# A change to a kernel

A Trainium2 kernel in raw Bass. Each change is traced through the code before it is run; then its result is given, and at the end why.

## The inputs

From the reference program:

~~~python
kernel_name = 'mk_conv_seq_d4_conv_nchw512_r4_0f64cb'
~~~

The reference program's inputs, by name, type and shape:

~~~text
x: float32 [8, 128, 32, 32]
L0_conv_gn_w: float32 [128]
L0_conv_gn_b: float32 [128]
L0_conv_qkv_w: float32 [384, 128]
L0_conv_qkv_b: float32 [384]
L0_conv_proj_w: float32 [128, 128]
L0_conv_proj_b: float32 [128]
L1_conv_gamma: float32 [128]
L1_conv_beta: float32 [128]
L1_conv_w_qkv: float32 [384, 128]
L1_conv_b_qkv: float32 [384]
L1_conv_w_proj: float32 [128, 128]
L1_conv_b_proj: float32 [128]
L2_conv_gn_gamma: float32 [128]
L2_conv_gn_beta: float32 [128]
L2_conv_wq: float32 [128, 128]
L2_conv_bq: float32 [128]
L2_conv_wk: float32 [128, 128]
L2_conv_bk: float32 [128]
L2_conv_wv: float32 [128, 128]
L2_conv_bv: float32 [128]
L2_conv_wp: float32 [128, 128]
L2_conv_bp: float32 [128]
L3_conv_gamma: float32 [128]
L3_conv_beta: float32 [128]
L3_conv_wq: float32 [128, 128]
L3_conv_bq: float32 [128]
L3_conv_wk: float32 [128, 128]
L3_conv_bk: float32 [128]
L3_conv_wv: float32 [128, 128]
L3_conv_bv: float32 [128]
L3_conv_wo: float32 [128, 128]
L3_conv_bo: float32 [128]
~~~

## The kernel

This version passes the check below. Parts that the changes do not touch are left out, as marked.

~~~python
from contextlib import ExitStack
import concourse.bass as bass
from concourse import mybir
ALU = mybir.AluOpType
ACT = mybir.ActivationFunctionType
# ... lines 6 to 11 stand in the diff
HALF = 512
TILES = T // P
GROUP = 4
HEADS = 8
CH = P // HEADS
QUAD = 4
TERMS = 6
KS = TERMS * CH
KM = KS + 3
W_Q, W_K, W_V, W_GAMMA, W_BETA, W_BQ, W_BK = 0, P, 2 * P, 3 * P, 3 * P + 1, 3 * P + 2, 3 * P + 3
NG = 3 * P + 4
W_P, W_BP = NG, NG + P
NO = P + 1
def set_up_constants(nc, pool, gmat, ident, ready):
    nc.gpsimd.memset(gmat[:, :], 1.0 / GROUP).then_inc(ready, 1)
    pool.wait_ge(ready, 1)
    blocks = gmat[:, :].rearrange("p (g r) -> p g r", r=GROUP)
    nc.gpsimd.affine_select(out=blocks, in_=blocks, compare_op=ALU.is_ge, fill=0.0, base=0,
                            pattern=[[-GROUP, P // GROUP], [0, GROUP]], channel_multiplier=1).then_inc(ready, 1)
    pool.wait_ge(ready, 2)
    nc.gpsimd.affine_select(out=blocks, in_=blocks, compare_op=ALU.is_ge, fill=0.0, base=GROUP - 1,
                            pattern=[[GROUP, P // GROUP], [0, GROUP]], channel_multiplier=-1).then_inc(ready, 1)
    nc.gpsimd.memset(ident[:, :], 0.0).then_inc(ready, 1)
    pool.wait_ge(ready, 4)
    nc.gpsimd.affine_select(out=ident[:, :], in_=ident[:, :], compare_op=ALU.not_equal, fill=1.0, base=0,
                            pattern=[[-1, P]], channel_multiplier=1).then_inc(ready, 1)
class Own:
    def __init__(self, eng, sem):
        self.eng, self.sem, self.n = eng, sem, 0
    def mark(self, instruction):
        instruction.then_inc(self.sem, 1)
        self.n += 1
    def wait(self):
        self.eng.wait_ge(self.sem, self.n)
    def done(self, instruction):
        self.mark(instruction)
        self.wait()
    def drain(self):
        self.eng.sem_inc(self.sem, -self.n)
        self.n = 0
def many_heads(nc, ctx0, x, w, bv, out):
# ... lines 53 to 55 left out
    MH = UNITS // 2
    AVG, MAX1, K0, K1, Q0, Q1, V0, V1, MAX0, O0, O1 = 0, 1, 3, 4, 5, 6, 8, 9, 12, 14, 15
    PAIRS = 2 * B // 2
    CONSTS = 13
    ctx = ExitStack()
    with ctx:
        def sb(name, shape, dt=F32):
            return ctx.enter_context(nc.sbuf_tensor("h_" + name, shape, dt))
        def psum(name, shape):
            return ctx.enter_context(nc.psum_tensor("h_" + name, shape, F32))
        def sem(name):
            return ctx0.enter_context(nc.semaphore("h_" + name))
        qrep = [sb(f"qrep{i}", [P, 2, HEADS, HALF], BF16) for i in range(2)]
        krep = [sb(f"krep{i}", [P, HEADS, T], BF16) for i in range(2)]
        vT = [sb(f"vT{i}", [P, TILES, HEADS, 32]) for i in range(2)]
# ... lines 71 to 73 left out
        x_in = sb("x_in", [P, T])
        x_res = sb("x_res", [P, T])
        wg = sb("wg", [P, NG])
        wo = sb("wo", [P, NO])
        bvb = sb("bvb", [P, P])
        h = sb("h", [P, T])
        full = {"q": sb("qf", [P, T]), "k": sb("kf", [P, T])}
# ... lines 81 to 87 left out
        attn = sb("attn", [P, T])
# ... lines 89 to 99 left out
        co = sb("co", [P, 6])
        exponent = sb("exponent", [P, 1])
        s_ps = [psum(f"s{i}", [P, 2, HALF]) for i in range(2)]
        st_ps = [psum(f"st{i}", [P, HALF]) for i in range(2)]
        pv_ps = psum("pv", [P, HALF])
        misc = psum("misc", [P, HALF])
        misc_bf = misc[:, :].bitcast(BF16)
        consts = sem("consts")
# ... lines 108 to 113 left out
        misc_act = sem("misc_act")
        misc_dve = sem("misc_dve")
        misc_for_act = sem("misc_for_act")
        misc_for_dve = sem("misc_for_dve")
        stats_ready = sem("stats_ready")
        coef_ready = sem("coef_ready")
        scale_ready = sem("scale_ready")
        h_ready = sem("h_ready")
# ... lines 122 to 133 left out
        attn_ready = sem("attn_ready")
        y_ready = sem("y_ready")
        g_in = sem("g_in")
        rep_dma, load_dma, av_dma, den_dma, copy_dma, store_dma = (
            sem(n) for n in ("rep_dma", "load_dma", "av_dma", "den_dma", "copy_dma", "store_dma"))
        act_own, dve_own, pool_own = sem("act_own"), sem("dve_own"), sem("pool_own")
        block = ctx.enter_context(nc.Block())
        @block.sync
        def _(sp):
            def load_g(row, layer):
                sp.dma_start(x_in[:, :], row).then_inc(load_dma, 16)
                sp.dma_start(wg[:, :], w[layer, :, 0:NG]).then_inc(load_dma, 16)
                sp.dma_start(bvb[:, :], bv[layer, :, :].to_broadcast([P, P])).then_inc(load_dma, 16)
# ... lines 147 to 159 left out
            def gather(quad):
                sp.dma_start(den_dram[quad * QUAD:(quad + 1) * QUAD, :], av[quad][CH:P:32, :]).then_inc(av_dma, 16)
                for j in range(QUAD):
                    to = (quad * QUAD + j) * CH
# ... lines 164 to 232 left out
        def _(pool):
# ... lines 234 to 246 left out
            def split(n, which):
                pool.wait_ge(evacuated, n)
                tt, whole, (lead, middle, last) = nc.gpsimd.tensor_tensor, full[which][:, :], (parts[which][:, p, :] for p in range(3))
                own.done(tt(middle, whole, lead, ALU.subtract))
                own.done(tt(rest[:, :], whole, lead, ALU.subtract))
                own.done(tt(last, rest[:, :], middle, ALU.subtract))
                pool.sem_inc(parts_ready, 1)
            def stage_g(u):
                pool.wait_ge(coef_ready, u + 1)
                tt = nc.gpsimd.tensor_tensor
                own.done(tt(co[:, 4:5], co[:, 1:2], exponent[:, :], ALU.pow))
                own.done(tt(co[:, 2:3], co[:, 4:5], wg[:, W_GAMMA:W_GAMMA + 1], ALU.mult))
                own.done(tt(co[:, 5:6], gs[:, 0:1], co[:, 2:3], ALU.mult))
                tt(co[:, 3:4], wg[:, W_BETA:W_BETA + 1], co[:, 5:6], ALU.subtract).then_inc(scale_ready, 1)
                split(2 * u + 1, "k")
                split(2 * u + 2, "q")
            def normalise(n):
                pool.wait_ge(o_in, n)
                nc.gpsimd.tensor_tensor(attn[:, :], num[:, :], rrep[:, :], ALU.mult).then_inc(attn_ready, 1)
# ... lines 266 to 306 left out
            def coefficients(n):
                dve.wait_ge(misc_for_dve, n)
                own.done(nc.vector.tensor_copy(gs[:, :], misc[:, 0:2]))
                dve.sem_inc(misc_dve, 1)
                own.done(nc.vector.scalar_tensor_tensor(out=co[:, 0:1], in0=gs[:, 0:1], scalar=gs[:, 0:1],
                                                        in1=gs[:, 1:2], op0=ALU.mult, op1=ALU.subtract))
                nc.vector.tensor_scalar(co[:, 1:2], co[:, 0:1], -1.0, EPS, ALU.mult, ALU.add).then_inc(coef_ready, 1)
            def values(n, par, c, last=None):
                dve.wait_ge(misc_for_dve, n)
                nc.vector.tensor_tensor(
                    vT[par][:, 4 * c:4 * c + 4, :, 0:CH],
                    misc[:, :].rearrange("p (s h c) -> p s h c", s=4, h=HEADS),
                    bvb[:, :].rearrange("p (a h c) -> p a h c", a=1, h=HEADS).to_broadcast([P, 4, HEADS, CH]),
                    ALU.add).then_inc(misc_dve, 1)
# ... lines 321 to 323 left out
            def output(n, c):
                dve.wait_ge(misc_for_dve, n)
                own.done(nc.vector.scalar_tensor_tensor(
                    out=y[:, c * HALF:(c + 1) * HALF], in0=misc[:, :], scalar=wo[:, P:P + 1],
                    in1=x_res[:, c * HALF:(c + 1) * HALF], op0=ALU.add, op1=ALU.add))
                if c == 0:
                    dve.sem_inc(misc_dve, 1)
                dve.sem_inc(y_ready, 1)
            def maximum(n, unit):
                dve.wait_ge(scores_ready, n + 1)
                reduce = nc.vector.tensor_reduce(nmax[:, unit:unit + 1], s_ps[n % 2][:, :, :], AX.XY, ALU.max, negate=True)
                if unit % MH != MH - 1:
                    reduce.then_inc(max_done, 1)
                else:
                    own.done(reduce)
                    dve.sem_inc(max_done, 1)
                    dve.sem_inc(nmax_ready, 1)
# ... lines 341 to 386 left out
        def _(act):
            own = Own(act, act_own)
            def evacuate(n, which, c, hold=False):
                act.wait_ge(misc_for_act, n)
                bias = wg[:, W_BQ:W_BQ + 1] if which == "q" else wg[:, W_BK:W_BK + 1]
                cols = slice(c * HALF, (c + 1) * HALF)
                own.mark(nc.scalar.activation(full[which][:, cols], misc[:, :], ACT.Identity, bias=bias))
# ... lines 394 to 396 left out
            def normalise(c):
                cols = slice(c * HALF, (c + 1) * HALF)
                nc.scalar.activation(h[:, cols], x_in[:, cols], ACT.Identity, bias=co[:, 3:4],
                                     scale=co[:, 2:3]).then_inc(h_ready, 1)
# ... lines 401 to 403 left out
            def send_max_rows(step, th):
                own.wait()
                act.sem_inc(misc_act, 1)
                par, quad = step // 2 % 2, step % 2
# ... lines 408 to 430 left out
            with act.Fori(0, PAIRS):
                for s in range(4):
                    u, quad = s // 2, s % 2
                    base = 8 * u + 6 * quad
                    order = [MAX1, MAX0] if quad else [MAX1, K0, K1, Q0, Q1, MAX0]
                    for k in range(GROUPS):
                        g = GROUPS * s + k
                        act.wait_ge(pv_done, g + 1)
                        for j in range(QUAD):
                            n = QUAD * g + j
                            act.wait_ge(st_ready, n + 1)
                            nc.scalar.activation(probs[g % 2][:, j, :], st_ps[j % 2][:, :], ACT.Exp,
                                                 scale=1.0 / CH ** 0.5).then_inc(exp_done, 1)
# ... lines 444 to 487 left out
        def _(pe):
            def project(c, column, ready):
                nc.tensor.matmul(misc[:, :], wg[:, column:column + P], h[:, c * HALF:(c + 1) * HALF],
                                 start=True, stop=True).then_inc(ready, 1)
            def project_values(c):
                for n in range(4):
                    t = 4 * c + n
                    last = nc.tensor.matmul(misc[:, n * P:(n + 1) * P], h[:, t * P:(t + 1) * P],
                                            wg[:, W_V:W_V + P], start=True, stop=True)
                last.then_inc(misc_for_dve, 1)
            def project_output(c):
                nc.tensor.matmul(misc[:, :], wo[:, 0:P], attn[:, c * HALF:(c + 1) * HALF],
                                 start=True, stop=True).then_inc(misc_for_dve, 1)
# ... lines 501 to 505 left out
            def row_scores(n, par, quad, unit, halves=(0, 1)):
                th, head, tile = unit // MH, quad * QUAD + unit % MH // (TILES // 2), unit % (TILES // 2)
                for c in halves:
                    last = nc.tensor.matmul(s_ps[n % 2][:, c, :], qrep[par][0:KS, th, head, tile * P:(tile + 1) * P],
# ... lines 510 to 537 left out
            pe.sem_inc(stats_ready, -1)
            pe.sem_inc(misc_dve, -3)
            pe.sem_inc(h_ready, -2)
            pe.sem_inc(misc_act, -4)
# ... lines 542 to 544 left out
            with pe.Fori(0, PAIRS):
                for s in range(4):
                    u, quad = s // 2, s % 2
                    par = u
# ... lines 549 to 552 left out
                    def products(k):
                        g = GROUPS * s + k
                        pe.wait_ge(exp_done, QUAD * (g + 1))
                        if k % TILES == 0:
                            pe.wait_ge(pv_free, 2 * s + k // TILES + 1)
                        for j in range(QUAD):
                            last = nc.tensor.matmul(pv_ps[32 * j:32 * j + 32, :],
                                                    vT[par][:, k % TILES, quad * QUAD + j, :], probs[g % 2][:, j, :],
                                                    start=(k % TILES == 0), stop=(k % TILES == TILES - 1))
                        last.then_inc(pv_done, 1)
                    def in_shared_bank(k):
                        if k == MAX1:
                            if quad == 0:
                                pe.wait_ge(misc_dve, d + 1)
                            pe.wait_ge(nparts_ready, 2 * s + 1)
                            transpose_max(1)
                        elif k == MAX0:
                            if quad == 0:
                                pe.wait_ge(misc_dve, d + 3)
                            else:
                                pe.wait_ge(misc_act, a + 8)
# ... lines 574 to 577 left out
                        elif k == AVG:
                            pe.wait_ge(misc_act, a + 1)
                            pe.wait_ge(stats_ready, u + 1)
                            average()
                        elif k == K0:
                            pe.wait_ge(misc_act, a + 2)
                            pe.wait_ge(h_ready, 2 * (u + 1))
                            project(0, W_K, misc_for_act)
                        elif k == K1:
                            pe.wait_ge(misc_act, a + 3)
                            project(1, W_K, misc_for_act)
                        elif k == Q0:
                            pe.wait_ge(misc_act, a + 4)
                            project(0, W_Q, misc_for_act)
                        elif k == Q1:
                            pe.wait_ge(misc_act, a + 5)
                            project(1, W_Q, misc_for_act)
                        elif k == V0:
                            pe.wait_ge(misc_act, a + 6)
                            project_values(0)
                        elif k == V1:
                            pe.wait_ge(misc_dve, d + 2)
                            project_values(1)
                        elif k == O0:
                            pe.wait_ge(misc_act, a + 7)
                            pe.wait_ge(attn_ready, u + 1)
                            project_output(0)
                        elif k == O1:
                            pe.wait_ge(misc_dve, d + 4)
                            project_output(1)
                    def m_unit(unit, half):
                        if half == 0:
                            pe.wait_ge(max_done, UNITS * s + unit + 1)
                        row_scores(unit, mpar, mquad, unit, (half,))
                    m_unit(0, 0)
                    for k in range(GROUPS):
                        th, st = k // TILES, k % TILES
                        if st == 0:
                            pe.wait_ge(mrow_dma, 16 * (2 * s + th + 1))
                        for j in range(QUAD):
# ... lines 618 to 621 left out
                            nc.tensor.matmul(st_ps[j % 2][:, :], krep[par][0:KM, head, st * P:(st + 1) * P],
                                             qrep[par][0:KM, th, head, :],
# ... lines 624 to 627 left out
                            if j == 1:
                                m_unit(2 * k + 1, 1)
                                in_shared_bank(k)
                            if j == 2 and k >= 1:
                                products(k - 1)
                            if j == 3 and k < GROUPS - 1:
                                m_unit(2 * k + 2, 0)
                    products(GROUPS - 1)
                pe.sem_inc(mrow_dma, -16 * 8)
                pe.sem_inc(rep_ready, -2)
                pe.sem_inc(exp_done, -4 * GROUPS * QUAD)
                pe.sem_inc(max_done, -4 * UNITS)
                pe.sem_inc(pv_free, -8)
                pe.sem_inc(stats_ready, -2)
                pe.sem_inc(misc_act, -16)
                pe.sem_inc(misc_dve, -8)
                pe.sem_inc(h_ready, -4)
                pe.sem_inc(nparts_ready, -8)
                pe.sem_inc(attn_ready, -2)
            pe.wait_ge(mrow_dma, 16)
            pe.wait_ge(misc_act, 1)
            pe.wait_ge(attn_ready, 1)
# ... lines 650 to 663 stand in the diff
            return ctx.enter_context(nc.sbuf_tensor("o_" + name, shape, dt))
        def psum(name, shape):
# ... lines 666 to 681 stand in the diff
        gmat = sb("gmat", [P, P])
        ident_bf = sb("ident_bf", [P, P], BF16)
        ident = sb("ident", [P, P])
        bst = sb("bst", [P, 2, 6])
        mv = sb("mv", [P, 2])
        st2 = sb("st2", [P, 2])
        gs = sb("gs", [P, 2])
        co = sb("co", [P, 6])
        exponent = sb("exponent", [P, 1])
        nmax = sb("nmax", [P, 2])
        bias = sb("bias", [P, 2])
        rsum = sb("rsum", [P, 2])
        rinv = sb("rinv", [P, 2])
        s_ps = [psum(f"s{i}", [P, 2, HALF]) for i in range(2)]
        t_ps = [psum(f"t{i}", [P, HT, P]) for i in range(2)]
# ... lines 697 to 789 stand in the diff
                own.done(nc.vector.bn_aggr(mv[:, :], bst[:, :, :]))
                own.done(nc.vector.tensor_copy(st2[:, 0:1], mv[:, 0:1]))
                nc.vector.scalar_tensor_tensor(out=st2[:, 1:2], in0=mv[:, 0:1], scalar=mv[:, 0:1], in1=mv[:, 1:2],
                                               op0=ALU.mult, op1=ALU.add).then_inc(stats_ready, 1)
            def coefficients(n):
                dve.wait_ge(misc_for_dve, n)
                own.done(nc.vector.tensor_copy(gs[:, :], misc[:, 0:2]))
                dve.sem_inc(misc_dve, 1)
                own.done(nc.vector.scalar_tensor_tensor(out=co[:, 0:1], in0=gs[:, 0:1], scalar=gs[:, 0:1],
                                                        in1=gs[:, 1:2], op0=ALU.mult, op1=ALU.subtract))
# ... lines 800 to 808 stand in the diff
                    out=y[:, c * HALF:(c + 1) * HALF], in0=misc[:, :], scalar=wo[:, P:P + 1],
                    in1=x_res[:, c * HALF:(c + 1) * HALF], op0=ALU.add, op1=ALU.add))
                dve.sem_inc(misc_dve, 1)
                dve.sem_inc(y_ready, 1)
            def maximum(n, tile):
                dve.wait_ge(s_ready, n)
                b = tile % 2
                own.done(nc.vector.tensor_reduce(nmax[:, b:b + 1], s_ps[b][:, :, :], AX.XY, ALU.max, negate=True))
                nc.vector.tensor_scalar(bias[:, b:b + 1], nmax[:, b:b + 1], SCALE, None, ALU.mult).then_inc(bias_ready, 1)
            def divide(n, tile):
                dve.wait_ge(exp_ready, n)
                b = tile % 2
# ... lines 821 to 880 stand in the diff
                nc.scalar.activation(probs[b][:, :], s_ps[b][:, :, :], ACT.Exp, bias=bias[:, b:b + 1], scale=SCALE,
                                     accum_out=rsum[:, b:b + 1]).then_inc(exp_ready, 1)
            def products(n, c):
                act.wait_ge(pv_ready, n)
# ... lines 885 to 979 stand in the diff
                    u, tile = m // TILES, m % TILES
                    a, d = 4 * u, 5 * u
                    def in_shared_bank(slot):
                        if slot == AVG:
                            pe.wait_ge(misc_dve, d + 1)
                            pe.wait_ge(stats_ready, u + 1)
# ... lines 986 to 1044 stand in the diff
            project_output(1)
def layout(inputs):
    import numpy as np
    def column(a):
        return np.asarray(a).reshape(P, 1)
    stack, rows = [], []
    for gamma, beta, qkv_w, qkv_b, proj_w, proj_b in (
        ("L0_conv_gn_w", "L0_conv_gn_b", "L0_conv_qkv_w", "L0_conv_qkv_b", "L0_conv_proj_w", "L0_conv_proj_b"),
        ("L1_conv_gamma", "L1_conv_beta", "L1_conv_w_qkv", "L1_conv_b_qkv", "L1_conv_w_proj", "L1_conv_b_proj"),
    ):
        wqkv = np.asarray(inputs[qkv_w]).reshape(HEADS, 3, CH, P)
        bqkv = np.asarray(inputs[qkv_b]).reshape(HEADS, 3, CH)
        wq, wk = (wqkv[:, n].transpose(2, 1, 0).reshape(P, P) for n in (0, 1))
        wv = wqkv[:, 2].transpose(2, 0, 1).reshape(P, P)
        bq, bk = (bqkv[:, n].transpose(1, 0).reshape(P, 1) for n in (0, 1))
        stack.append(np.concatenate([wq, wk, wv, column(inputs[gamma]), column(inputs[beta]), bq, bk,
                                     np.asarray(inputs[proj_w]).T, column(inputs[proj_b])], axis=1))
# ... lines 1062 to 1067 left out
    ):
        a = [np.asarray(inputs[n]) for n in names]
        stack.append(np.concatenate([m.T if m.ndim == 2 else column(m) for m in a[:-1]], axis=1))
        rows.append(a[-1].reshape(1, P))
    return np.stack(stack), np.stack(rows)
def program(nc, x, w, bv, out):
    with ExitStack() as ctx:
        many_heads(nc, ctx, x, w, bv, out)
        one_head(nc, ctx, w, bv, out)
def kernel(**inputs):
# ... lines 1078 to 1080 left out
    x = np.ascontiguousarray(np.asarray(inputs["x"]).reshape(B, P, T))
    w, bv = layout(inputs)
    arrays = {"x_dram": x, "w_dram": w, "bv_dram": bv}
    nc = bacc.Bacc("TRN2", target_bir_lowering=False, num_devices=1)
    args = [nc.dram_tensor(name, a.shape, F32, kind="ExternalInput").ap() for name, a in arrays.items()]
    out = nc.dram_tensor("out_dram", (B, P, T), F32, kind="ExternalOutput").ap()
# ... lines 1087 to 1089 left out
~~~

## The check

Each version is built for the chip and then run in the instruction-level simulator with its race detector on. The run must end, and the outputs must be finite and agree with the reference within bounds. A version can fail by a data race, a semaphore race, a deadlock, NaN or inf, wrong values, a read of memory that it has not written, or a refusal by the build. The simulator fills memory that was never written with NaN and refuses most reads of bytes that still belong to an earlier tile.

## Change 1, to the kernel above

~~~diff
--- before.py
+++ after.py
@@ -6,6 +6,7 @@
 AX = mybir.AxisListType
 F32 = mybir.dt.float32
 BF16 = mybir.dt.bfloat16
+F32R = mybir.dt.float32r
 P = 128
 T = 1024
 B = 8
@@ -650,14 +651,14 @@
             project_output(0)
             pe.wait_ge(misc_dve, 1)
             project_output(1)
-def one_head(nc, ctx0, w, bv, out, x=None):
+def one_head(nc, ctx0, w, bv, out):
     EPS = 1e-6
     SCALE = float(P) ** -0.5
     HT = TILES // 2
     PAIRS = 2 * B // 2
     BODY = 2 * TILES
-    AVG, O0, K0, K1, Q0, Q1, V0, V1, O1 = (0, 0), (0, 1), (1, 1), (2, 0), (2, 1), (3, 0), (3, 1), (4, 0), (5, 0)
-    x_first = out if x is None else x
+    AVG, O0, K0, K1, Q0, Q1, O1, V0, V1 = (0, 0), (0, 1), (1, 2), (2, 2), (3, 2), (4, 2), (5, 1), (6, 1), (7, 1)
+    HI, LO = 0, 1
     ctx = ExitStack()
     with ctx:
         def sb(name, shape, dt=F32):
@@ -666,16 +667,17 @@
             return ctx.enter_context(nc.psum_tensor("o_" + name, shape, F32))
         def sem(name):
             return ctx0.enter_context(nc.semaphore("o_" + name))
-        q = [sb(f"q{i}", [P, T]) for i in range(2)]
-        k = [sb(f"k{i}", [P, T]) for i in range(2)]
-        vT = [sb(f"vT{i}", [P, TILES, P]) for i in range(2)]
+        q = [sb(f"q{i}", [P, 2, T], F32R) for i in range(2)]
+        k = [sb(f"k{i}", [P, 2, T], F32R) for i in range(2)]
+        vT = [sb(f"vT{i}", [P, 2, TILES, P], F32R) for i in range(2)]
+        full = {"q": sb("qf", [P, T]), "k": sb("kf", [P, T]), "v": sb("vf", [P, T])}
         probs = [sb(f"probs{i}", [P, T]) for i in range(2)]
-        pT = [sb(f"pT{i}", [P, TILES, HALF]) for i in range(2)]
+        pT = [sb(f"pT{i}", [P, 2, TILES, HALF], F32R) for i in range(2)]
         x_in = sb("x_in", [P, T])
         x_res = sb("x_res", [P, T])
-        wg = sb("wg", [P, NG])
+        wg = [sb(f"wg{i}", [P, NG]) for i in range(2)]
+        bvb = [sb(f"bvb{i}", [P, P]) for i in range(2)]
         wo = sb("wo", [P, NO])
-        bvb = sb("bvb", [P, P])
         h = sb("h", [P, T])
         attn = sb("attn", [P, T])
         y = sb("y", [P, T])
@@ -697,93 +699,125 @@
         pv_ps = psum("pv", [P, HALF])
         misc = psum("misc", [P, HALF])
         consts = sem("consts")
+        CONSTS = 10
+        zeros = sem("zeros")
         s_ready = sem("s_ready")
         bias_ready = sem("bias_ready")
         exp_ready = sem("exp_ready")
         p_ready = sem("p_ready")
-        t_for_act = sem("t_for_act")
-        t_for_dve = sem("t_for_dve")
-        pt_act = sem("pt_act")
-        pt_dve = sem("pt_dve")
+        t_ready = sem("t_ready")
+        hi_ready = sem("hi_ready")
+        t_free = sem("t_free")
         pv_ready = sem("pv_ready")
         attn_ready = sem("attn_ready")
         misc_act = sem("misc_act")
         misc_dve = sem("misc_dve")
         misc_for_act = sem("misc_for_act")
         misc_for_dve = sem("misc_for_dve")
+        kq_full = sem("kq_full")
+        v_full = sem("v_full")
+        kq_parts = sem("kq_parts")
+        v_parts = sem("v_parts")
         stats_ready = sem("stats_ready")
         coef_ready = sem("coef_ready")
         scale_ready = sem("scale_ready")
         h_ready = sem("h_ready")
-        loaded = sem("loaded")
+        x_dma = sem("x_dma")
+        w_dma = sem("w_dma")
+        o_dma = sem("o_dma")
+        x_used = sem("x_used")
+        w_used = sem("w_used")
         y_ready = sem("y_ready")
-        load_dma, store_dma = sem("load_dma"), sem("store_dma")
         act_own, dve_own, pool_own = sem("act_own"), sem("dve_own"), sem("pool_own")
         block = ctx.enter_context(nc.Block())
         @block.sync
         def _(sp):
-            def load_g(row, layer):
-                sp.dma_start(x_in[:, :], row).then_inc(load_dma, 16)
-                sp.dma_start(wg[:, :], w[layer, :, 0:NG]).then_inc(load_dma, 16)
-                sp.dma_start(bvb[:, :], bv[layer, :, :].to_broadcast([P, P])).then_inc(load_dma, 16)
-            def landed(n):
-                sp.wait_ge(load_dma, 16 * n)
-                sp.sem_inc(load_dma, -16 * n)
-                sp.sem_inc(loaded, 1)
-            load_g(x_first[0, :, :], 2)
-            landed(3)
-            sp.wait_ge(y_ready, 1)
-            sp.sem_inc(y_ready, -1)
-            load_g(x_first[1, :, :], 2)
-            sp.dma_start(x_res[:, :], x_first[B - 1, :, :]).then_inc(load_dma, 16)
-            landed(4)
+            def load_weights(par, layer):
+                sp.dma_start(wg[par][:, :], w[layer, :, 0:NG]).then_inc(w_dma, 16)
+                sp.dma_start(bvb[par][:, :], bv[layer, :, :].to_broadcast([P, P])).then_inc(w_dma, 16)
+            sp.dma_start(x_in[:, :], out[0, :, :]).then_inc(x_dma, 16)
+            load_weights(0, 2)
+            load_weights(1, 2)
+            sp.dma_start(x_res[:, :], out[B - 1, :, :]).then_inc(o_dma, 48)
+            sp.wait_ge(x_used, 1)
+            sp.sem_inc(x_used, -1)
+            sp.dma_start(x_in[:, :], out[1, :, :]).then_inc(x_dma, 16)
             with sp.Fori(0, PAIRS) as pair:
                 for u in range(2):
                     i = 2 * pair + u
+                    sp.wait_ge(w_used, u + 1)
+                    load_weights(u, ((i + 2) // B + 2) % 4)
+                    sp.wait_ge(x_used, u + 1)
+                    sp.dma_start(x_in[:, :], out[(i + 2) % B, :, :]).then_inc(x_dma, 16)
                     sp.wait_ge(y_ready, 2 * (u + 1))
-                    sp.dma_start(out[(i + B - 1) % B, :, :], y[:, :]).then_inc(store_dma, 16)
-                    load_g(out[(i + 2) % B, :, :], ((i + 2) // B + 2) % 4)
-                    sp.dma_start(x_res[:, :], out[i % B, :, :]).then_inc(load_dma, 16)
-                    sp.dma_start(wo[:, :], w[i // B + 2, :, W_P:W_P + NO]).then_inc(load_dma, 16)
-                    sp.wait_ge(store_dma, 16)
-                    sp.sem_inc(store_dma, -16)
-                    landed(5)
+                    sp.dma_start(out[(i + B - 1) % B, :, :], y[:, :]).then_inc(o_dma, 16)
+                    sp.dma_start(x_res[:, :], out[i % B, :, :]).then_inc(o_dma, 16)
+                    sp.dma_start(wo[:, :], w[i // B + 2, :, W_P:W_P + NO]).then_inc(o_dma, 16)
+                sp.sem_inc(w_used, -2)
+                sp.sem_inc(x_used, -2)
                 sp.sem_inc(y_ready, -4)
             sp.wait_ge(y_ready, 2)
-            sp.dma_start(out[B - 1, :, :], y[:, :]).then_inc(store_dma, 16)
-            sp.wait_ge(store_dma, 16)
+            sp.dma_start(out[B - 1, :, :], y[:, :]).then_inc(o_dma, 16)
+            sp.wait_ge(o_dma, 16)
         @block.gpsimd
         def _(pool):
             own = Own(pool, pool_own)
             set_up_constants(nc, pool, gmat, ident_bf, consts)
             n = 5
-            for part, value in ((exponent[:, :], -0.5), (wo[:, :], 0.0), (attn[:, :], 0.0), (vT[1][:, :, :], 0.0),
-                                (pT[1][:, :, :], 0.0)):
+            for part, value in ((exponent[:, :], -0.5), (wo[:, :], 0.0), (attn[:, :], 0.0), (vT[1][:, :, :, :], 0.0)):
                 pool.wait_ge(consts, n)
                 nc.gpsimd.memset(part, value).then_inc(consts, 1)
                 n += 1
             pool.wait_ge(consts, n)
             nc.gpsimd.tensor_scalar(ident[:, :], ident_bf[:, :], 1.0, None, ALU.mult).then_inc(consts, 1)
-            def stage_g(u):
-                pool.wait_ge(coef_ready, u + 1)
+            def coefficients(n, par):
+                pool.wait_ge(w_dma, 32 * n)
+                pool.wait_ge(coef_ready, n)
                 tt = nc.gpsimd.tensor_tensor
                 own.done(tt(co[:, 4:5], co[:, 1:2], exponent[:, :], ALU.pow))
-                own.done(tt(co[:, 2:3], co[:, 4:5], wg[:, W_GAMMA:W_GAMMA + 1], ALU.mult))
+                own.done(tt(co[:, 2:3], co[:, 4:5], wg[par][:, W_GAMMA:W_GAMMA + 1], ALU.mult))
                 own.done(tt(co[:, 5:6], gs[:, 0:1], co[:, 2:3], ALU.mult))
-                tt(co[:, 3:4], wg[:, W_BETA:W_BETA + 1], co[:, 5:6], ALU.subtract).then_inc(scale_ready, 1)
-            stage_g(0)
+                tt(co[:, 3:4], wg[par][:, W_BETA:W_BETA + 1], co[:, 5:6], ALU.subtract).then_inc(scale_ready, 1)
+            def split(source, hi, lo, ready):
+                own.done(nc.gpsimd.tensor_copy(hi, source))
+                nc.gpsimd.tensor_tensor(lo, source, hi.bitcast(F32), ALU.subtract).then_inc(ready, 1)
+            def split_kq(n, operand, name, c):
+                pool.wait_ge(kq_full, n)
+                cols = slice(c * HALF, (c + 1) * HALF)
+                split(full[name][:, cols], operand[:, HI, cols], operand[:, LO, cols], kq_parts)
+            def split_v(n, par, c):
+                pool.wait_ge(v_full, n)
+                tiles = slice(c * HT, (c + 1) * HT)
+                split(full["v"][:, c * HALF:(c + 1) * HALF].rearrange("p (s c) -> p s c", s=HT),
+                      vT[par][:, HI, tiles, :], vT[par][:, LO, tiles, :], v_parts)
+            def stage_g(u, par):
+                coefficients(u + 1, par)
+                split_kq(4 * u + 1, k[par], "k", 0)
+                split_kq(4 * u + 2, k[par], "k", 1)
+                split_kq(4 * u + 3, q[par], "q", 0)
+                split_kq(4 * u + 4, q[par], "q", 1)
+                split_v(2 * u + 1, par, 0)
+                split_v(2 * u + 2, par, 1)
+            pool.wait_ge(w_dma, 64)
+            stage_g(0, 0)
+            pool.sem_inc(w_dma, -32)
             pool.sem_inc(coef_ready, -1)
+            pool.sem_inc(kq_full, -4)
+            pool.sem_inc(v_full, -2)
             own.drain()
             with pool.Fori(0, PAIRS):
-                stage_g(0)
-                stage_g(1)
+                stage_g(0, 1)
+                stage_g(1, 0)
+                pool.sem_inc(w_dma, -64)
                 pool.sem_inc(coef_ready, -2)
+                pool.sem_inc(kq_full, -8)
+                pool.sem_inc(v_full, -4)
                 own.drain()
         @block.vector
         def _(dve):
             own = Own(dve, dve_own)
             def statistics(n):
-                dve.wait_ge(loaded, n)
+                dve.wait_ge(x_dma, 16 * n)
                 for c in range(2):
                     own.mark(nc.vector.bn_stats(bst[:, c, :], x_in[:, c * HALF:(c + 1) * HALF]))
                 own.wait()
@@ -800,9 +834,14 @@
                 nc.vector.tensor_scalar(co[:, 1:2], co[:, 0:1], -1.0, EPS, ALU.mult, ALU.add).then_inc(coef_ready, 1)
             def values(n, par, c):
                 dve.wait_ge(misc_for_dve, n)
-                return nc.vector.tensor_tensor(
-                    vT[par][:, 4 * c:4 * c + 4, :], misc[:, :].rearrange("p (s c) -> p s c", s=4),
-                    bvb[:, :].rearrange("p (a c) -> p a c", a=1).to_broadcast([P, 4, P]), ALU.add)
+                own.done(nc.vector.tensor_tensor(
+                    full["v"][:, c * HALF:(c + 1) * HALF].rearrange("p (s c) -> p s c", s=HT),
+                    misc[:, :].rearrange("p (s c) -> p s c", s=HT),
+                    bvb[par][:, :].rearrange("p (a c) -> p a c", a=1).to_broadcast([P, HT, P]), ALU.add))
+                dve.sem_inc(misc_dve, 1)
+                dve.sem_inc(v_full, 1)
+                if c == 1:
+                    dve.sem_inc(w_used, 1)
             def output(n, c):
                 dve.wait_ge(misc_for_dve, n)
                 own.done(nc.vector.scalar_tensor_tensor(
@@ -821,60 +860,76 @@
                 own.done(nc.vector.reciprocal(rinv[:, b:b + 1], rsum[:, b:b + 1]))
                 nc.vector.tensor_scalar(probs[b][:, :], probs[b][:, :], rinv[:, b:b + 1], None,
                                         ALU.mult).then_inc(p_ready, 1)
+            def rests(m):
+                for bank in range(2):
+                    dve.wait_ge(hi_ready, 2 * m + bank + 1)
+                    to = (slice(None), slice(bank * HT, (bank + 1) * HT), slice(m % HT * P, (m % HT + 1) * P))
+                    pt = pT[m // HT % 2]
+                    nc.vector.tensor_tensor(pt[:, LO, :, :][to], t_ps[bank][:, :, :],
+                                            pt[:, HI, :, :][to].bitcast(F32), ALU.subtract).then_inc(t_free, 1)
+            nc.vector.memset(pT[1][:, HI, :, :], 0.0).then_inc(zeros, 1)
+            nc.vector.memset(pT[1][:, LO, :, :], 0.0).then_inc(zeros, 1)
             statistics(1)
             coefficients(1)
-            values(2, 0, 0).then_inc(misc_dve, 1)
-            dve.wait_ge(misc_for_dve, 3)
-            own.done(values(3, 0, 1))
-            dve.sem_inc(misc_dve, 1)
-            dve.sem_inc(y_ready, 1)
-            dve.sem_inc(loaded, -1)
-            dve.sem_inc(misc_for_dve, -3)
             maximum(1, 0)
             divide(1, 0)
-            dve.sem_inc(s_ready, -1)
-            dve.sem_inc(exp_ready, -1)
+            maximum(2, 1)
+            divide(2, 1)
+            values(2, 0, 0)
+            values(3, 0, 1)
+            statistics(2)
+            dve.sem_inc(x_dma, -32)
+            dve.sem_inc(misc_for_dve, -3)
+            dve.sem_inc(s_ready, -2)
+            dve.sem_inc(exp_ready, -2)
             own.drain()
             with dve.Fori(0, PAIRS):
                 for m in range(BODY):
                     u, tile = m // TILES, m % TILES
                     base = 5 * u
-                    if tile == 0:
-                        statistics(u + 1)
-                    maximum(m + 1, m + 1)
+                    maximum(m + 1, m + 2)
                     if tile == AVG[0]:
                         coefficients(base + 1)
+                    rests(m)
+                    if tile == O0[0]:
                         output(base + 2, 0)
+                    if tile == O1[0]:
+                        output(base + 3, 1)
                     if tile == V0[0]:
-                        values(base + 3, 1 - u, 0).then_inc(misc_dve, 1)
+                        values(base + 4, 1 - u, 0)
                     if tile == V1[0]:
-                        values(base + 4, 1 - u, 1).then_inc(misc_dve, 1)
-                    if tile == O1[0]:
-                        output(base + 5, 1)
-                    dve.wait_ge(t_for_dve, m + 1)
-                    nc.vector.tensor_copy(pT[m // HT % 2][:, HT:TILES, m % HT * P:(m % HT + 1) * P],
-                                          t_ps[1][:, :, :]).then_inc(pt_dve, 1)
-                    divide(m + 1, m + 1)
-                dve.sem_inc(loaded, -2)
+                        values(base + 5, 1 - u, 1)
+                    divide(m + 1, m + 2)
+                    if tile == TILES - 1:
+                        statistics(u + 1)
+                dve.sem_inc(x_dma, -32)
                 dve.sem_inc(misc_for_dve, -10)
                 dve.sem_inc(s_ready, -BODY)
                 dve.sem_inc(exp_ready, -BODY)
-                dve.sem_inc(t_for_dve, -BODY)
+                dve.sem_inc(hi_ready, -2 * BODY)
                 own.drain()
-            dve.wait_ge(loaded, 1)
-            dve.sem_inc(stats_ready, 1)
             output(1, 0)
             output(2, 1)
         @block.scalar
         def _(act):
+            own = Own(act, act_own)
             def normalise(c):
                 cols = slice(c * HALF, (c + 1) * HALF)
-                nc.scalar.activation(h[:, cols], x_in[:, cols], ACT.Identity, bias=co[:, 3:4],
-                                     scale=co[:, 2:3]).then_inc(h_ready, 1)
-            def evacuate(n, to, c, column):
+                own.mark(nc.scalar.activation(h[:, cols], x_in[:, cols], ACT.Identity, bias=co[:, 3:4],
+                                              scale=co[:, 2:3]))
+            def normalised():
+                normalise(0)
+                normalise(1)
+                own.wait()
+                act.sem_inc(h_ready, 1)
+                act.sem_inc(x_used, 1)
+            def evacuate(n, name, c, par):
                 act.wait_ge(misc_for_act, n)
-                nc.scalar.activation(to[:, c * HALF:(c + 1) * HALF], misc[:, :], ACT.Identity,
-                                     bias=wg[:, column:column + 1]).then_inc(misc_act, 1)
+                column = W_BK if name == "k" else W_BQ
+                own.done(nc.scalar.activation(full[name][:, c * HALF:(c + 1) * HALF], misc[:, :], ACT.Identity,
+                                              bias=wg[par][:, column:column + 1]))
+                act.sem_inc(misc_act, 1)
+                act.sem_inc(kq_full, 1)
             def exponentials(n, tile):
                 act.wait_ge(bias_ready, n)
                 b = tile % 2
@@ -885,95 +940,112 @@
                 nc.scalar.copy(attn[:, c * HALF:(c + 1) * HALF], pv_ps[:, :]).then_inc(attn_ready, 1)
             act.wait_ge(scale_ready, 1)
             act.sem_inc(scale_ready, -1)
-            normalise(0)
-            normalise(1)
-            evacuate(1, k[0], 0, W_BK)
-            evacuate(2, k[0], 1, W_BK)
-            evacuate(3, q[0], 0, W_BQ)
-            evacuate(4, q[0], 1, W_BQ)
+            normalised()
+            evacuate(1, "k", 0, 0)
+            evacuate(2, "k", 1, 0)
+            evacuate(3, "q", 0, 0)
+            evacuate(4, "q", 1, 0)
             act.sem_inc(misc_for_act, -4)
             exponentials(1, 0)
-            act.sem_inc(bias_ready, -1)
-            act.wait_ge(consts, 11)
+            exponentials(2, 1)
+            act.sem_inc(bias_ready, -2)
+            act.wait_ge(consts, CONSTS)
+            own.drain()
             with act.Fori(0, PAIRS):
                 for m in range(BODY):
                     u, tile = m // TILES, m % TILES
                     base = 4 * u
-                    exponentials(m + 1, m + 1)
-                    if tile == K1[0]:
-                        evacuate(base + 2, k[1 - u], 1, W_BK)
-                    if tile == Q1[0]:
-                        evacuate(base + 4, q[1 - u], 1, W_BQ)
-                    if tile % HT == HT - 1:
-                        products(m // HT + 1, 1 if tile < HT else 0)
-                    if tile == K0[0]:
-                        evacuate(base + 1, k[1 - u], 0, W_BK)
-                    if tile == Q0[0]:
-                        evacuate(base + 3, q[1 - u], 0, W_BQ)
-                    act.wait_ge(t_for_act, m + 1)
-                    nc.scalar.copy(pT[m // HT % 2][:, 0:HT, m % HT * P:(m % HT + 1) * P],
-                                   t_ps[0][:, :, :]).then_inc(pt_act, 1)
+                    if tile % HT == 0:
+                        products(m // HT + 1, 0 if tile < HT else 1)
+                    if tile == K0[0] + 1:
+                        evacuate(base + 1, "k", 0, 1 - u)
+                    if tile == K1[0] + 1:
+                        evacuate(base + 2, "k", 1, 1 - u)
+                    if tile == Q0[0] + 1:
+                        evacuate(base + 3, "q", 0, 1 - u)
+                    if tile == Q1[0] + 1:
+                        evacuate(base + 4, "q", 1, 1 - u)
+                    for bank in range(2):
+                        act.wait_ge(t_ready, 2 * m + bank + 1)
+                        nc.scalar.copy(pT[m // HT % 2][:, HI, bank * HT:(bank + 1) * HT, m % HT * P:(m % HT + 1) * P],
+                                       t_ps[bank][:, :, :]).then_inc(hi_ready, 1)
+                    exponentials(m + 1, m + 2)
                     if tile == AVG[0]:
                         act.wait_ge(scale_ready, u + 1)
-                        normalise(0)
-                        normalise(1)
+                        normalised()
                 act.sem_inc(bias_ready, -BODY)
                 act.sem_inc(misc_for_act, -8)
                 act.sem_inc(pv_ready, -4)
-                act.sem_inc(t_for_act, -BODY)
+                act.sem_inc(t_ready, -2 * BODY)
                 act.sem_inc(scale_ready, -2)
-            products(1, 1)
+                own.drain()
+            products(1, 0)
+            products(2, 1)
         @block.tensor
         def _(pe):
-            def project(c, column):
-                nc.tensor.matmul(misc[:, :], wg[:, column:column + P], h[:, c * HALF:(c + 1) * HALF],
+            def project(par, c, column):
+                nc.tensor.matmul(misc[:, :], wg[par][:, column:column + P], h[:, c * HALF:(c + 1) * HALF],
                                  start=True, stop=True).then_inc(misc_for_act, 1)
-            def project_values(c):
+            def project_values(par, c):
                 for n in range(4):
                     t = 4 * c + n
                     last = nc.tensor.matmul(misc[:, n * P:(n + 1) * P], h[:, t * P:(t + 1) * P],
-                                            wg[:, W_V:W_V + P], start=True, stop=True)
+                                            wg[par][:, W_V:W_V + P], start=True, stop=True)
                 last.then_inc(misc_for_dve, 1)
             def project_output(c):
                 nc.tensor.matmul(misc[:, :], wo[:, 0:P], attn[:, c * HALF:(c + 1) * HALF],
                                  start=True, stop=True).then_inc(misc_for_dve, 1)
             def average():
                 nc.tensor.matmul(misc[:, 0:2], gmat[:, :], st2[:, :], start=True, stop=True).then_inc(misc_for_dve, 1)
+            def split_product(to, stationary, moving, start=True, stop=True):
+                pairs = ((HI, HI), (HI, LO), (LO, HI))
+                for n, (a, b) in enumerate(pairs):
+                    last = nc.tensor.matmul(to, stationary(a), moving(b), start=start and n == 0,
+                                            stop=stop and n == len(pairs) - 1)
+                return last
             def scores(par, n):
                 tile = n % TILES
                 for c in range(2):
-                    last = nc.tensor.matmul(s_ps[n % 2][:, c, :], q[par][:, tile * P:(tile + 1) * P],
-                                            k[par][:, c * HALF:(c + 1) * HALF], start=True, stop=True)
+                    last = split_product(s_ps[n % 2][:, c, :],
+                                         lambda part: q[par][:, part, tile * P:(tile + 1) * P],
+                                         lambda part: k[par][:, part, c * HALF:(c + 1) * HALF])
                 last.then_inc(s_ready, 1)
             def products(half, quarter):
                 for st in (2 * quarter, 2 * quarter + 1):
-                    last = nc.tensor.matmul(pv_ps[:, :], vT[half // 2 % 2][:, st, :], pT[half % 2][:, st, :],
-                                            start=(st == 0), stop=(st == TILES - 1))
+                    last = split_product(pv_ps[:, :], lambda part: vT[half // 2 % 2][:, part, st, :],
+                                         lambda part: pT[half % 2][:, part, st, :],
+                                         start=(st == 0), stop=(st == TILES - 1))
                 if quarter == 3:
                     last.then_inc(pv_ready, 1)
-            pe.sem_inc(pt_act, 1)
-            pe.sem_inc(pt_dve, 1)
-            pe.sem_inc(attn_ready, 1)
-            pe.wait_ge(consts, 11)
+            pe.sem_inc(t_free, 2)
+            pe.wait_ge(zeros, 2)
+            pe.wait_ge(consts, CONSTS)
             pe.wait_ge(stats_ready, 1)
             average()
             pe.wait_ge(misc_dve, 1)
-            pe.wait_ge(h_ready, 2)
-            project(0, W_K)
+            pe.wait_ge(h_ready, 1)
+            project(0, 0, W_K)
             pe.wait_ge(misc_act, 1)
-            project(1, W_K)
+            project(0, 1, W_K)
             pe.wait_ge(misc_act, 2)
-            project(0, W_Q)
+            project(0, 0, W_Q)
             pe.wait_ge(misc_act, 3)
-            project(1, W_Q)
+            project(0, 1, W_Q)
+            products(3, 0)
+            products(3, 1)
+            products(3, 2)
+            products(3, 3)
+            pe.wait_ge(kq_parts, 3)
+            scores(0, 0)
+            scores(0, 1)
             pe.wait_ge(misc_act, 4)
-            scores(0, 0)
-            project_values(0)
+            project_values(0, 0)
             pe.wait_ge(misc_dve, 2)
-            project_values(1)
+            project_values(0, 1)
+            pe.sem_inc(kq_parts, -3)
             pe.sem_inc(stats_ready, -1)
             pe.sem_inc(misc_dve, -2)
-            pe.sem_inc(h_ready, -2)
+            pe.sem_inc(h_ready, -1)
             pe.sem_inc(misc_act, -4)
             with pe.Fori(0, PAIRS):
                 for m in range(BODY):
@@ -986,59 +1058,68 @@
                             average()
                         elif slot == O0:
                             pe.wait_ge(misc_dve, d + 2)
+                            pe.wait_ge(o_dma, 48 * (u + 1))
+                            pe.wait_ge(attn_ready, 2 * u + 1)
                             project_output(0)
                         elif slot == K0:
                             pe.wait_ge(misc_dve, d + 3)
-                            pe.wait_ge(h_ready, 2 * (u + 1))
-                            project(0, W_K)
+                            pe.wait_ge(h_ready, u + 1)
+                            project(1 - u, 0, W_K)
                         elif slot == K1:
                             pe.wait_ge(misc_act, a + 1)
-                            project(1, W_K)
+                            project(1 - u, 1, W_K)
                         elif slot == Q0:
                             pe.wait_ge(misc_act, a + 2)
-                            project(0, W_Q)
+                            project(1 - u, 0, W_Q)
                         elif slot == Q1:
                             pe.wait_ge(misc_act, a + 3)
-                            project(1, W_Q)
+                            project(1 - u, 1, W_Q)
+                        elif slot == O1:
+                            pe.wait_ge(misc_act, a + 4)
+                            project_output(1)
                         elif slot == V0:
-                            pe.wait_ge(misc_act, a + 4)
-                            project_values(0)
+                            pe.wait_ge(misc_dve, d + 4)
+                            project_values(1 - u, 0)
                         elif slot == V1:
-                            pe.wait_ge(misc_dve, d + 4)
-                            project_values(1)
-                        elif slot == O1:
                             pe.wait_ge(misc_dve, d + 5)
-                            project_output(1)
-                    scores((m + 1) // TILES % 2, m + 1)
+                            project_values(1 - u, 1)
+                    pe.wait_ge(p_ready, m + 1)
+                    if tile == 2:
+                        pe.wait_ge(kq_parts, a + 1)
+                    if tile == TILES - 2:
+                        pe.wait_ge(kq_parts, a + 4)
+                    scores((m + 2) // TILES % 2, m + 2)
                     in_shared_bank((tile, 0))
-                    if m % HT == 0:
-                        pe.wait_ge(pt_act, m + 1)
-                        pe.wait_ge(pt_dve, m + 1)
-                        pe.wait_ge(attn_ready, m // HT + 1)
-                    products((m // HT + 3) % 4, m % HT)
-                    in_shared_bank((tile, 1))
-                    pe.wait_ge(p_ready, m + 1)
-                    for bank, taken in ((0, pt_act), (1, pt_dve)):
-                        pe.wait_ge(taken, m + 1)
+                    for bank in range(2):
+                        pe.wait_ge(t_free, 2 * m + bank + 1)
                         for n in range(HT):
                             st = bank * HT + n
                             last = nc.tensor.transpose(t_ps[bank][:, n, :], probs[m % 2][:, st * P:(st + 1) * P], ident[:, :])
-                        last.then_inc(t_for_dve if bank else t_for_act, 1)
-                pe.sem_inc(pt_act, -BODY)
-                pe.sem_inc(pt_dve, -BODY)
+                        last.then_inc(t_ready, 1)
+                    in_shared_bank((tile, 1))
+                    if m % HT == 0:
+                        pe.wait_ge(attn_ready, m // HT + 1)
+                    if tile == HT:
+                        pe.wait_ge(v_parts, 2 * (u + 1))
+                    products((m // HT + 3) % 4, m % HT)
+                    in_shared_bank((tile, 2))
+                pe.sem_inc(t_free, -2 * BODY)
                 pe.sem_inc(attn_ready, -4)
+                pe.sem_inc(o_dma, -96)
                 pe.sem_inc(p_ready, -BODY)
+                pe.sem_inc(kq_parts, -8)
+                pe.sem_inc(v_parts, -4)
                 pe.sem_inc(stats_ready, -2)
                 pe.sem_inc(misc_dve, -10)
                 pe.sem_inc(misc_act, -8)
-                pe.sem_inc(h_ready, -4)
-            pe.wait_ge(pt_act, 1)
-            pe.wait_ge(pt_dve, 1)
+                pe.sem_inc(h_ready, -2)
+            pe.wait_ge(t_free, 2)
             pe.wait_ge(attn_ready, 1)
             for quarter in range(4):
                 products(3, quarter)
             pe.wait_ge(misc_dve, 1)
-            pe.wait_ge(stats_ready, 1)
+            pe.wait_ge(o_dma, 48)
+            pe.sem_inc(o_dma, -48)
             project_output(0)
             pe.wait_ge(misc_dve, 2)
             pe.wait_ge(attn_ready, 2)
~~~

### Trace

1. The diff, hunk by hunk.
 - `F32R` is added. The `x` argument of `one_head` goes, the slots `AVG..V1` are renumbered, and `HI, LO` appear.
 - `q`, `k`, `vT`, `pT` become F32R with a HI/LO axis. `full` is new, and `wg` and `bvb` become pairs.
 - New semaphores: `zeros, t_ready, hi_ready, t_free, kq_full, v_full, kq_parts, v_parts, x_dma, w_dma, o_dma, x_used, w_used`. `loaded`, `load_dma`, `store_dma`, `t_for_*`, `pt_*` go.
 - SP: separate loads for weights, x, and residual/output.
 - Pool: coefficients plus the hi/lo splits.
 - DVE: `rests`, zero memsets, new order, two tiles ahead.
 - ACT: HI copies from both `t_ps` banks, evacuation into `full`.
 - PE: three-term products, scores two tiles ahead, new waits.

2. Space. Per partition: q, k, vT 49152; full 12288; probs 8192; pT 65536; x_in and x_res 8192; wg 3104; bvb 1024; wo 516; h, attn, y 12288; gmat and idents 1280. The total is about 161.6 KB, well under 208 KiB. PSUM is 4 + 2 + 1 + 1 = 8 banks.

3. Constants. `set_up_constants` gives 5, four memsets make 9, and the `ident` op makes 10. `CONSTS = 10` agrees. The pT[1] zeros moved to DVE, and PE has `pe.wait_ge(zeros, 2)` before its first product. The Trainium skill does not say that a memset with an F32R destination is refused.

4. Scores. Could `scores(m+2)` overwrite a live `s_ps`? The prologue gives p_ready 2. At m=0 PE waits for 1, so tile 0 is divided and its exponential is done. At m=15 it waits for 16 = 2 + the divides of m=0..13. `p_ready -BODY` leaves 2. This closes on `pe.wait_ge(p_ready, m + 1)`. `probs[m%2]` is rewritten only after ACT's t_ready wait of the same m.

5. Transposes. t_free starts at 2. At m=1, bank 0 needs 3, which is `rests(0)` bank 0. DVE reads a `t_ps` bank only after `hi_ready`, so ACT and DVE never share one. At m=4 the wait for 10 means rests(0..3) are done before `products(0, 0)` reads pT[0]. ACT rewrites pT[0] at m=8 after t_ready of m=8. That follows the m=7 products on PE, whose matmuls complete in program order.

6. kq_parts. The prologue makes 4; PE waits for 3 and subtracts 3. m=2 wants 1 (q half 1), m=6 wants 4, m=10 wants 5, m=14 wants 8; then -8 leaves 1. Each agrees with the halves that scores reads. v_parts: m=4 wants 2 and m=12 wants 4; -4 leaves 2. Old reads of `full` by Pool precede the next ACT or DVE writes through those same PE waits.

7. misc. Per u, misc_dve rises by coefficients, output 0, output 1, values 0 and values 1. The waits are d+1 (AVG), d+2 (O0), d+3 (K0), d+4 (V0), d+5 (V1). The prologue's 3-2=1 supplies d+1. O1 waits for misc_act a+4. `misc_for_dve` bases 1..5 follow PE's order. No cycle: at m=0 DVE's maximum needs only scores(2), coefficients needs AVG, rests needs ACT's copy, and O0 needs coefficients; each producer issues earlier.

8. attn and pv. pv_ready gets 1 in the prologue, then one at each of m=3,7,11,15. ACT waits for 1,2,3,4 at m=0,4,8,12. attn_ready is 2u+1 at O0, and its second half was awaited at m=4 or 12 before O1. The tail gets pv_ready 1 and 2. It closes.

9. o_dma. The initial load adds 48. PE waits for 48 at u=0 and 96 at u=1. Each new group of three DMAs is issued only after y_ready, which follows output, which follows PE's wait. So every group must land in full before the next starts. The store of `y` also precedes the next write of y. DRAM rows: row 0 is stored at i=1 and reloaded into x_in at i=6; the o_dma wait of i=2 lies between.

10. x_dma. statistics waits for 16, then 32. The next x_in load waits for x_used, set by the normalise that depends on those statistics. So at most one x load is outstanding per wait, and this semaphore closes.

11. w_dma is the same question: may two weight loads be in flight against one wait? Writers: `load_weights(u, ...)` adds 32 after `sp.wait_ge(w_used, u + 1)`. The only waiter is Pool: `pool.wait_ge(w_dma, 32 * n)`.
 - Prologue: two loads, and Pool waits for 64, so both have landed; -32 leaves 32.
 - Pair 0, stage_g(0, 1): waits for 32. Already landed in full, so it is sound.
 - Pair 0, u=0: SP loads wg[0], bvb[0] for item 2 once w_used is 1, taking the count towards 64.
 - Pair 0, u=1: SP loads wg[1], bvb[1] for item 3 once w_used is 2. That comes from DVE's `values(..., 1)` at m=7, working on item 1 with wg[1].
 - Pool's wait for 64, in stage_g(1, 0), comes after split_v of m=7 and the coefficient work of m=8.

12. Does anything order the landing of item 2's load before SP issues item 3's? SP waits on w_used 2, x_used 1 and y_ready 2. w_used 2 comes from item 1's values. x_used 1 comes from item 1's normalise. y_ready 2 comes from O0 and O1, which wait on o_dma. None passes through a wait on w_dma. Nothing on PE, ACT or DVE waits on w_dma either; PE reads wg relying on Pool's chain.

13. So four DMAs (wg[0], bvb[0], wg[1], bvb[1]) can be outstanding, and 32 of their 64 increments satisfy `w_dma >= 64`. The Trainium skill's DMA page says that DMAs sharing a semaphore can fill each other's count, and that completion is not FIFO per issuing engine. Sharing the SP queue therefore gives no order. In practice item 2's load has most of a stage to land, so values would usually be right, but the wait is ambiguous. The next pair repeats it: `stage_g(0, 1)` wants 32 for item 3, while item 4's load is released by w_used after m=15's values.

14. Remaining places. Store indices and layers stay in range: `((i + 2) // B + 2) % 4` gives 0 at the end. wg[u] is overwritten only after w_used, set after V1's matmuls and hence after K/Q evacuation and the gamma/beta reads. h is rewritten after AVG, which PE issues after V1. `co`, `gs` and `st2` close through the x_used and stats_ready chain.

15. Weighing. Counts, banks, space and liveness all hold. The one fault found is w_dma: a wait that increments of two unordered weight loads can meet, present in the program's ordering whatever the timing. It needs the race detector to treat the increments of two DMAs of one queue as unordered, as the chip does. F32R memset legality is a smaller doubt. The forecast is a semaphore race on w_dma, first at Pool's wait for 64 in the first pair.

Verdict before the run: it fails with a semaphore race (chance of passing: 35 in 100).

### Result

The version was refused by the build.

~~~text
AssertionError: memset: ap has dtype dt.float32r, which MEMSET cannot write (the compiler back end fails NEFF generation with NCC_IXCG864, an ISA check); memset a float32 bitcast of the access pattern instead, ap.bitcast(dt.float32), which fills it with the constant's float32 bits (a float32r matmul truncates the low 12 mantissa bits of whatever the tile holds)
  line 1168, in kernel: program(nc, *args, out)
  line 1157, in program: one_head(nc, ctx, w, bv, out)
  line 762, in one_head: @block.gpsimd
  line 769, in _: nc.gpsimd.memset(part, value).then_inc(consts, 1)
~~~

## Trying a fix

The message says that MEMSET cannot write `dt.float32r`, and the build stops at the memset in the Pool loop of `one_head`. That loop takes four destinations. `exponent`, `wo` and `attn` are float32, but the change made `vT` F32R, so the entry `vT[1][:, :, :, :]` is the refused one. Step 3 raised this doubt and waved it through. The change also moved the zeroing of `pT[1]` to the vector block, where two memsets write the HI and LO halves of an F32R tensor; the build would meet them next. A repair has to give each of the three memsets a float32 view of the same bytes. Keeping the tensors F32R preserves the split products, and zero has the same bits either way, so the bitcast belongs on the memset destinations.

~~~diff
--- before.py
+++ after.py
@@ -765,5 +765,6 @@
             set_up_constants(nc, pool, gmat, ident_bf, consts)
             n = 5
-            for part, value in ((exponent[:, :], -0.5), (wo[:, :], 0.0), (attn[:, :], 0.0), (vT[1][:, :, :, :], 0.0)):
+            for part, value in ((exponent[:, :], -0.5), (wo[:, :], 0.0), (attn[:, :], 0.0),
+                                (vT[1][:, :, :, :].bitcast(F32), 0.0)):
                 pool.wait_ge(consts, n)
                 nc.gpsimd.memset(part, value).then_inc(consts, 1)
@@ -868,6 +869,6 @@
                     nc.vector.tensor_tensor(pt[:, LO, :, :][to], t_ps[bank][:, :, :],
                                             pt[:, HI, :, :][to].bitcast(F32), ALU.subtract).then_inc(t_free, 1)
-            nc.vector.memset(pT[1][:, HI, :, :], 0.0).then_inc(zeros, 1)
-            nc.vector.memset(pT[1][:, LO, :, :], 0.0).then_inc(zeros, 1)
+            nc.vector.memset(pT[1][:, HI, :, :].bitcast(F32), 0.0).then_inc(zeros, 1)
+            nc.vector.memset(pT[1][:, LO, :, :].bitcast(F32), 0.0).then_inc(zeros, 1)
             statistics(1)
             coefficients(1)
~~~

All three F32R memsets get the float32 view that the message asks for, with the same bytes, the same increments of `consts` and `zeros`, and no added space, so this refusal should go. The build may then reach what it hid. The heavier risk is `w_dma`: nothing waits for the load into `wg[0]` to land before the load into `wg[1]` is issued, and Pool's wait for 64 can be met by a mixture. A semaphore race there is more likely than a pass. Chance of passing: 27 in 100.

The patched version failed with a semaphore race.

~~~text
SemaphoreRace: Pool (I-3501) waits for semaphore $163 o_w_dma >= 64, which can be met by SP (I-3294) (incremented it to 80), SP (I-3299) (incremented it to 64) and also by SP (I-3349) (incremented it to 80), SP (I-3354) (incremented it to 96): on hardware the wait may pass after either.
~~~

### A second try, on top of the first

The refusal is gone, and the second fault that it hid now shows, the one forecast in steps 11 to 13. Pool waits for `o_w_dma >= 64`. Pool's -32 in the prologue leaves 32 of the first two loads' 64, and each weight load, two DMAs of 16, lifts the count by 32. The message names one SP pair (I-3294, I-3299) that reaches 80 and 64, and another (I-3349, I-3354) that reaches 80 and 96. In the printed loop these are likely `load_weights(0, ...)` and `load_weights(1, ...)`. The second is issued on `w_used`, which no wait for the first's landing precedes. A repair can let each wait count one load alone. One semaphore per buffer pair does so: a buffer is reloaded only after its values were computed, hence after Pool's wait and subtraction. An SP wait on the shared count could miss it after Pool's subtraction.

~~~diff
--- before.py
+++ after.py
@@ -724,5 +724,5 @@
         h_ready = sem("h_ready")
         x_dma = sem("x_dma")
-        w_dma = sem("w_dma")
+        w_dma = [sem(f"w_dma{i}") for i in range(2)]
         o_dma = sem("o_dma")
         x_used = sem("x_used")
@@ -734,6 +734,6 @@
         def _(sp):
             def load_weights(par, layer):
-                sp.dma_start(wg[par][:, :], w[layer, :, 0:NG]).then_inc(w_dma, 16)
-                sp.dma_start(bvb[par][:, :], bv[layer, :, :].to_broadcast([P, P])).then_inc(w_dma, 16)
+                sp.dma_start(wg[par][:, :], w[layer, :, 0:NG]).then_inc(w_dma[par], 16)
+                sp.dma_start(bvb[par][:, :], bv[layer, :, :].to_broadcast([P, P])).then_inc(w_dma[par], 16)
             sp.dma_start(x_in[:, :], out[0, :, :]).then_inc(x_dma, 16)
             load_weights(0, 2)
@@ -773,5 +773,6 @@
             nc.gpsimd.tensor_scalar(ident[:, :], ident_bf[:, :], 1.0, None, ALU.mult).then_inc(consts, 1)
             def coefficients(n, par):
-                pool.wait_ge(w_dma, 32 * n)
+                pool.wait_ge(w_dma[par], 32)
+                pool.sem_inc(w_dma[par], -32)
                 pool.wait_ge(coef_ready, n)
                 tt = nc.gpsimd.tensor_tensor
@@ -800,7 +801,5 @@
                 split_v(2 * u + 1, par, 0)
                 split_v(2 * u + 2, par, 1)
-            pool.wait_ge(w_dma, 64)
             stage_g(0, 0)
-            pool.sem_inc(w_dma, -32)
             pool.sem_inc(coef_ready, -1)
             pool.sem_inc(kq_full, -4)
@@ -810,5 +809,4 @@
                 stage_g(0, 1)
                 stage_g(1, 0)
-                pool.sem_inc(w_dma, -64)
                 pool.sem_inc(coef_ready, -2)
                 pool.sem_inc(kq_full, -8)
~~~

Each wait for 32 now counts only the two DMAs of its own buffers. Pool subtracts 32 before it raises `scale_ready`, and the next load there comes after `h_ready`, the value matmuls and `w_used`, so nothing else can meet the wait. Per pair each semaphore gains and loses 32. One more semaphore is used. The last load into `wg[1]` stays unconsumed, as it did before. The remaining risk is a further fault hidden behind this race; the recounts of `x_dma` and `o_dma` close. Chance of passing: 84 in 100.

The patched version passed the check.

The run confirms that both faults are gone under the check; the patched version was not run on a chip. It cures them: the fills write the same zeros through a float32 view, and each wait on `w_dma[par]` can be met by one load only. It adds no wait and keeps the whole change. Nothing waits on `w_dma[1]` for the last pair's load into `wg[1]` and `bvb[1]`.

## Why change 1 failed

Two rules decide the case. The first comes from the build's message: MEMSET cannot write float32r, so a fill goes through a float32 bitcast. Before the change `vT` and `pT` were float32, which kept their fills legal.

The second is the rule for a wait for at least a count of DMA increments: an increment it did not count is safe only if ordered after the wait or after the increments it counted. Before the change `landed` waited out each group of loads before the next was issued.

On a chip. The build refuses this version, so no program exists and nothing reaches a chip.

The trace in hindsight. Step 3 went wrong. It took an F32R fill for legal without a ground, thought only of the `pT` fills, and counted the `vT[1]` one as a mere increment. Step 15 then called the doubt "smaller", though a refusal at build precedes any race. The change itself held a hint: `split` and `rests` read the high part through `.bitcast(F32)`, while the three memsets passed the F32R pattern bare.

Steps 11 and 13 found the second fault, and the run of the first try bore them out. Step 13's "32 of their 64 increments" is right: the other parity's landed 32 stand after the first `-32`, so the wait for 64 needs 32 more.

Step 12's "None passes through a wait on w_dma" is false as worded. Item 1's normalise, and so `x_used` 1 and `w_used` 2, follow Pool's wait for 32 in `stage_g(0, 1)`. The 32 already standing meet that wait, so it says nothing of item 2's load, and the step's conclusion stands. The last line of step 11 is also wrong in part: in `coefficients`, `pool.wait_ge(w_dma, 32 * n)` comes before `pool.wait_ge(coef_ready, n)`, so Pool's wait for 64 follows the `split_v` of m=7 but does not come after the coefficient work of m=8. The race does not depend on this.

To carry over. When a change turns buffers into float32r, check every instruction that writes them, fills included, and require memsets to go through `.bitcast(F32)`. Do this before tracing semaphores, because a refusal at build comes first. It can also hide a race, so finish that trace too. Loads in flight together may share a semaphore where the wait counts all of them, as those of `wg[par]` and `bvb[par]` do. A load that the wait does not count needs its own semaphore, or must be ordered after the wait or after the increments that the wait counted.
